# A change to a kernel

A Trainium2 kernel in raw Bass. Each change is traced through the code before it is run; then its result is given, and at the end why.

## The inputs

From the reference program:

~~~python
kernel_name = 'mk_prb_d1_jaxref_r8_9ae71d'
_drawn_inputs = setup_inputs
def setup_inputs(seed: int=0):
    np.random.seed(seed)
    _w = jnp.asarray
    def _L0_attn_setup():
        import jax, jax.numpy as jnp
        import numpy as np
        IN_DIM = 128
        OUT_DIM = 128
        key = jax.random.key(seed)
        ks = jax.random.split(key, 7)
        B, S = (4, 256)
        x = jax.random.normal(ks[0], (B, S, IN_DIM), dtype=jnp.float32)
        s = 1.0 / np.sqrt(IN_DIM)
        Wk = jax.random.uniform(ks[1], (OUT_DIM, IN_DIM), minval=-s, maxval=s, dtype=jnp.float32)
        Wq = jax.random.uniform(ks[2], (OUT_DIM, IN_DIM), minval=-s, maxval=s, dtype=jnp.float32)
        Wv = jax.random.uniform(ks[3], (OUT_DIM, IN_DIM), minval=-s, maxval=s, dtype=jnp.float32)
        bk = jax.random.uniform(ks[4], (OUT_DIM,), minval=-s, maxval=s, dtype=jnp.float32)
        bq = jax.random.uniform(ks[5], (OUT_DIM,), minval=-s, maxval=s, dtype=jnp.float32)
        bv = jax.random.uniform(ks[6], (OUT_DIM,), minval=-s, maxval=s, dtype=jnp.float32)
        return {'x': x, 'Wk': Wk, 'bk': bk, 'Wq': Wq, 'bq': bq, 'Wv': Wv, 'bv': bv}
    _L0_attn_in = _L0_attn_setup()
    def _L0_ffn_setup():
        import jax, jax.numpy as jnp
        import numpy as np
        D_MODEL = 128
        D_HIDDEN = 512
        NUM_BANKS = 16
        NUM_SELECTED = 2
        key = jax.random.key(seed)
        ks = jax.random.split(key, 7)
        s = 0.02
        return {'tensor': jax.random.normal(ks[0], (4, 128, D_MODEL), dtype=jnp.float32), 'Wr': jax.random.normal(ks[1], (D_MODEL, NUM_BANKS), dtype=jnp.float32) * s, 'br': jnp.zeros((NUM_BANKS,), dtype=jnp.float32), 'W1': jax.random.normal(ks[2], (NUM_BANKS, D_MODEL, D_HIDDEN), dtype=jnp.float32) * s, 'b1': jnp.zeros((NUM_BANKS, D_HIDDEN), dtype=jnp.float32), 'W2': jax.random.normal(ks[3], (NUM_BANKS, D_HIDDEN, D_MODEL), dtype=jnp.float32) * s, 'b2': jnp.zeros((NUM_BANKS, D_MODEL), dtype=jnp.float32)}
    _L0_ffn_in = _L0_ffn_setup()
    _d = {'L0_attn_x': _L0_attn_in['x'], 'L0_attn_Wk': _L0_attn_in['Wk'], 'L0_attn_bk': _L0_attn_in['bk'], 'L0_attn_Wq': _L0_attn_in['Wq'], 'L0_attn_bq': _L0_attn_in['bq'], 'L0_attn_Wv': _L0_attn_in['Wv'], 'L0_attn_bv': _L0_attn_in['bv'], 'L0_ffn_Wr': _L0_ffn_in['Wr'], 'L0_ffn_br': _L0_ffn_in['br'], 'L0_ffn_W1': _L0_ffn_in['W1'], 'L0_ffn_b1': _L0_ffn_in['b1'], 'L0_ffn_W2': _L0_ffn_in['W2'], 'L0_ffn_b2': _L0_ffn_in['b2']}
    _x0 = _d['L0_attn_x']
    _d['L0_attn_x'] = jax.random.normal(jax.random.fold_in(jax.random.key(seed), 1), (2, 1024, 128), dtype=_x0.dtype)
    del _x0
    return _d
def setup_inputs(seed=0):
    import zlib
    import numpy as np
    out = dict(_drawn_inputs(seed))
    spreads = {'L0_ffn_br': (0.0, 0.617), 'L0_ffn_b1': (0.0, 0.8), 'L0_ffn_b2': (0.0, 0.621)}
    factors = {'L0_attn_bk': 64.0,
     'L0_attn_bq': 30.672,
     'L0_ffn_Wr': 3.811,
     'L0_ffn_W1': 7.095,
     'L0_ffn_W2': 5.466,
     'L0_attn_Wq': 3.09}
    for name, (base, spread) in spreads.items():
        noise = np.random.default_rng([zlib.crc32(name.encode()), seed]).standard_normal(out[name].shape)
        drawn = base * np.exp(spread * noise) if base else spread * noise
        out[name] = jnp.asarray(drawn.astype(out[name].dtype))
    for name, factor in factors.items():
        out[name] = (out[name] * factor).astype(out[name].dtype)
    return out
~~~

## The kernel

This version passes the check below. Parts that the changes do not touch are left out, as marked.

~~~python
import itertools
from contextlib import ExitStack
import concourse.bass as bass
from concourse import mybir
ALU = mybir.AluOpType
ACT = mybir.ActivationFunctionType
AX = mybir.AxisListType
F32 = mybir.dt.float32
F16 = mybir.dt.float16
BF16 = mybir.dt.bfloat16
I32 = mybir.dt.int32
U32 = mybir.dt.uint32
P = 128
HUGE = 3.0e38
def attention_and_top2_experts(nc, x, Wk, bk, Wq, bq, Wv, bv, Wr, br, W1, b1, W2, b2, out):
    B, S, D = x.shape
    E = Wr.shape[1]
    HID = W1.shape[2]
    K = 2
    NT = B * S // P
    TB = S // P
    NCH = HID // P
    TILES = K * NT + E - 1
    EPS = 1e-5
    SCALE = float(D) ** -0.5
    G = 4
    NG = NT // G
    TOP = 8
    assert D == P and HID == NCH * P and E <= 16
    ROW = D + 2
    TILE_COLS = TILES + 1
    LOST = 1 << 20
    WG = 4
    NW = E // WG
    NHB, NYB, NXS, NPB = 3, 6, 4, 4
    AHEAD = 3
    CLOSE = 5
    XG = [0, 1, 2, 3, 4, 8, 12, 24, 36, TILES]
    PG = [0, 4, 8, 12, 24, 36, TILES]
    IDS = 12
    IN_WORD = 6
    WORDS = TILE_COLS // IN_WORD
    assert WORDS * IN_WORD == TILE_COLS
    NYL = 8
    TYL = NT // NYL
    NDIAG = NT // 2
    NPE = NDIAG // TYL
    LAST = 2
    FIRST, SECOND = 4, 6
    WARM_UP = 7
    ACT_TILES = [(0,), (0, 1), (0, 1), (0, 1)]
    POOL_TILES = [(1,), (2, 3), (), ()]
    DVE_TILES = [(2, 3), (), (2, 3), (2, 3)]
    GATES = 13
    DIAGS = GATES + 4
    ADDS = [GATES + 5 + 2 * g for g in range(NG)]
    VR = D + E
    REGION = B * S + P
    slots_dram = nc.dram_tensor("slots_dram", (E * REGION, ROW), I32).ap()
    pairs_dram = nc.dram_tensor("pairs_dram", (NT * P * K, D), F32).ap()
    with ExitStack() as ctx:
        def sb(name, shape, dt):
            return ctx.enter_context(nc.sbuf_tensor(name, shape, dt))
        def sem(name):
            return ctx.enter_context(nc.semaphore(name))
        xin = sb("xin", [P, NT, D], F32)
        rows = sb("rows", [P, NT, ROW], F32)
        xT = sb("xT", [P, NT * P], F32)
        qT = sb("qT", [P, NT * P], F32)
        kT = sb("kT", [P, NT * P], F32)
# ... lines 71 to 118 left out
        erow = sb("erow", [P, 2 * TILE_COLS + E + NYB], I32)
        sent_of = sb("sent_of", [P, 2, NYB], F32)
        sixteens = sb("sixteens", [P, IN_WORD], F32)
        weighted = sb("weighted", [P, WORDS, IN_WORD], F32)
# ... lines 123 to 126 left out
        floored = sb("floored", [P, E], F32)
# ... lines 128 to 136 left out
        rsum = sb("rsum", [P, NT], F32)
        rinv = sb("rinv", [P, NT], F32)
        tick = sb("tick", [P, 2, 480], F32)
        loaded = sb("loaded", [P, 1], F32)
        slots = sb("slots", [P, TILES, ROW], F32)
        slots_i = slots[:, :, :].rearrange("p t c -> p (t c)").bitcast(I32).rearrange("p (t c) -> p t c", t=TILES)
        flat_slots = slots[:, :, :].rearrange("p t c -> p (t c)")
        assert NT * K * D <= (E - 1) * HID
        pairs = w2[:, :, :].rearrange("p e h -> p (e h)")[:, 0:NT * K * D].rearrange("p (t k d) -> p t k d", k=K, d=D)
        rows_u = rows[:, :, :].rearrange("p t c -> p (t c)").bitcast(U32).rearrange("p (t c) -> p t c", t=NT)
        rows_i = rows[:, :, :].rearrange("p t c -> p (t c)").bitcast(I32).rearrange("p (t c) -> p t c", t=NT)
        taken = [0]
        def early(n):
            a = taken[0]
            taken[0] += n
            assert taken[0] <= TILES * ROW
            return flat_slots[:, a:a + n]
        def early_f16(n):
            return early(n // 2).bitcast(F16)
        blank = early(ROW)
        stats = early(NT * 6).rearrange("p (t c) -> p t c", t=NT)
        before = early_f16(P)
        ones16 = early_f16(P)
        wqkv = early(3 * D).rearrange("p (n d) -> p n d", n=3)
        wqkT = early(2 * D).rearrange("p (n d) -> p n d", n=2)
        wvr = early(VR)
        pick = early(NT * TOP).bitcast(U32).rearrange("p (t n) -> p t n", n=TOP)
        pos = early(NT * E).rearrange("p (t e) -> p t e", e=E)
        keep = early_f16(E * G).rearrange("p (e t) -> p e t", e=E)
        chosen = early_f16(E * NT).rearrange("p (g e t) -> p g e t", g=NG, e=E)
        sofar = early_f16(E * NT).rearrange("p (g e t) -> p g e t", g=NG, e=E)
        hid_w, xslot_w = NHB * HID, NXS * D
        assert hid_w + xslot_w <= NT * P
        hid = xT[:, 0:hid_w].rearrange("p (s h) -> p s h", s=NHB)
        xslot = xT[:, hid_w:hid_w + xslot_w].bitcast(F16).rearrange("p (s a d) -> p s a d", s=NXS, a=2)
        diag = [a[:, :].rearrange("p (t s) -> p t s", s=P) for a in (qT, kT)]
        w1lo = w1[:, :, :].rearrange("p e h -> p (e h)").bitcast(F16).rearrange("p (e h) -> p e h", e=2 * E)
        pS = [ctx.enter_context(nc.psum_tensor(f"pS{n}", [P, 1024], F32)) for n in range(2)]
        pT = [ctx.enter_context(nc.psum_tensor(f"pT{n}", [P, 512], F32)) for n in range(2)]
        pOO = ctx.enter_context(nc.psum_tensor("pOO", [P, 1024], F32))
        pO = [pOO[:, 512 * n:512 * n + 512] for n in range(2)]
        def pA(n):
            return pS[n % 4 // 2][:, 512 * (n % 2):512 * (n % 2) + 512]
        def values_of(g):
            both = pS[1] if g == 1 else pOO
            return both[:, :].rearrange("p (a c) -> p a c", a=2)[:, :, 0:2 * VR].rearrange("p a (b c) -> p a b c", b=2)
        def pQ(n):
            return pA(n % 2) if n < NG else pA(1 if n == NG + 1 else 3)
        x_in = [sem(f"x_in{g}") for g in range(NG)]
        wv_in = sem("wv_in")
        wr_in = sem("wr_in")
        wqk_in = sem("wqk_in")
        brb_in = sem("brb_in")
        bqk_in = sem("bqk_in")
# ... lines 191 to 218 left out
        lg_read = sem("lg_read")
        total_read = sem("total_read")
        sofar_done = sem("sofar_done")
        ranks_done = sem("ranks_done")
        slotrow_done = sem("slotrow_done")
        spread_done = sem("spread_done")
        erow_made = sem("erow_made")
        erow_done = sem("erow_done")
        words_done = sem("words_done")
# ... lines 228 to 232 left out
        v_copied = sem("v_copied")
# ... lines 234 to 236 left out
        scale_done = sem("scale_done")
# ... lines 238 to 247 left out
        o_done = sem("o_done")
        o_read = sem("o_read")
# ... lines 250 to 267 left out
        def summed(c):
            return TYL * c + (c == NPE - 1), TYL * c + TYL
        def sums_of(c):
            return pA(TILES + c)[:, 0:TYL * D]
        def words_on(engine):
            _, got = nc.values_load_multi_w_load_instructions(
                words[0:1, :], engines=[engine], min_val=0, max_val=16 ** IN_WORD - 1,
                skip_runtime_bounds_check_because="sums of numbers below 16")
            return got
        def expert_of(got, j):
            return got[j // IN_WORD] // 16 ** (j % IN_WORD) % 16
        def groups_until(t):
            return sum(-(-(u % TB + 1) // G) for u in range(t))
        def chunk_of(j):
            return [n for n, a in enumerate(XG) if a <= j][-1]
        SQUARES = {0: (0,), 1: (1,), 2: (2,), 3: (3, 4), 4: (5, 6), 5: (7, 8), 6: (9, 10, 11), 7: (12, 13, 14, 15)}
        HIGH = {12: (0, 1), 13: (2,), 14: (3, 4)}
        LOW = {13: (0, 1)}
        HIGH_LATE = {j: (j + 5,) for j in range(E - 5)}
        LOW_LATE = {j: (j + 3,) for j in range(E - 3)}
        ORDER = [n for i in range(NPE) for n in (NPE + i, i)]
        DONE = [NPE] + [n for i in range(1, NPE) for n in (NPE + i, i - 1)] + [NPE - 1]
        @block.sync
        def _(sp):
            def load_x(g):
                sp.dma_start(xin[:, G * g:G * g + G, :], x_v[:, G * g:G * g + G, :]).then_inc(x_in[g], 16)
            load_x(0)
            load_x(1)
            sp.dma_start(wqkv[:, 2, :], Wv).then_inc(wv_in, 16)
            sp.dma_start(wvr[:, D:VR], Wr).then_inc(wr_in, 16)
            sp.dma_start(wqkv[:, 0, :], Wq).then_inc(wqk_in, 16)
            sp.dma_start(wqkv[:, 1, :], Wk).then_inc(wqk_in, 16)
# ... lines 300 to 314 left out
            def rows_from(a, z):
                for b in range(a, z, IDS):
                    _, got = nc.values_load_multi_w_load_instructions(
                        erow[0:1, b:min(b + IDS, z)], engines=[mybir.EngineType.SP], min_val=0, max_val=E * REGION - P,
                        skip_runtime_bounds_check_because="the rows of the experts' regions")
                    yield from got
            sp.wait_ge(erow_done, 1)
            sp.wait_ge(blank_made, 1)
            for row in rows_from(2 * TILE_COLS, 2 * TILE_COLS + E):
                sp.dma_start(slots_dram[bass.ds(row, P), :], blank.bitcast(I32)).then_inc(blank_sent, 16)
            first_rows = list(rows_from(TILE_COLS, TILE_COLS + IDS))
            sp.wait_ge(proj_done, 2 * NG)
            sp.wait_ge(values_done, NG)
            sp.wait_ge(slotrow_done, NG)
            sp.wait_ge(blank_sent, 16 * E)
            sp.wait_ge(rows_sent, 16 * K * NT)
# ... lines 331 to 340 left out
            for n, c in enumerate(DONE):
                here = slice(TYL * c, TYL * c + TYL)
                sp.wait_ge(res_done, n + 1)
                sp.dma_start(out_v[:, here, :], xin[:, here, :]).then_inc(out_sent, 16)
            for n in range(NYB):
                sp.wait_ge(y_sent[n], 16 * len(range(n, TILES, NYB)))
            sp.wait_ge(out_sent, 16 * NYL)
        @block.gpsimd
        def _(pool):
            made = [0]
            def step(ins):
                made[0] += 1
                ins.then_inc(pool_step, 1)
                pool.wait_ge(pool_step, made[0])
# ... lines 355 to 383 left out
            def normalise(g):
                pool.wait_ge(nbias_done, g + 1)
                for t in (G * g + i for i in POOL_TILES[g]):
                    ins = pool.tensor_scalar(rows[:, t, 0:D], xin[:, t, :], rstd[:, t:t + 1], nbias[:, t:t + 1],
                                             ALU.mult, ALU.add)
                ins.then_inc(xn_pool, 1)
            normalise(0)
            normalise(1)
            pool.wait_ge(xn_pool, 2)
            for g in range(NG):
                pool.wait_ge(xn_act, g + 1)
                pool.wait_ge(xn_dve, max(g, 1))
                pool.wait_ge(slotrow_done, g + 1)
                for k, t in itertools.product(range(K), range(G * g, G * g + G)):
                    pool.indirect_dma_start(slots_dram, bass.IndirectOffsetOnAxis(ap=slotrow[:, k, t:t + 1], axis=0),
                                            rows_i[:, t, :], None).then_inc(rows_sent, 16)
                    step(pool.memset(tick[:, 0, 0:256], 0.0))
            for j in range(TILES):
                if j in PG:
                    pool.wait_ge(pair_done, PG.index(j) + 1)
                pool.wait_ge(y_done, j + 1)
                pool.indirect_dma_start(pairs_dram, bass.IndirectOffsetOnAxis(ap=pair[:, j:j + 1], axis=0),
                                        ybuf[:, j % NYB, :], None, bounds_check=NT * P * K - 1,
                                        oob_is_err=False).then_inc(y_sent[j % NYB], 16)
                if j < TILES - CLOSE:
                    if j >= 2:
                        pool.wait_ge(room_made, j - 1)
                    pool.memset(tick[:, j % 2, :], 0.0).then_inc(room_made, 1)
        @block.scalar
        def _(act):
            act.wait_ge(ident_made, 1)
            def std_of(g):
                act.wait_ge(var_done, g + 1)
                nc.scalar.activation(std[:, G * g:G * g + G], mv[:, G * g:G * g + G, 1], ACT.Sqrt,
                                     bias=epsc[:, :]).then_inc(std_done, 1)
            def normalise(g):
                act.wait_ge(nbias_done, g + 1)
                for t in (G * g + i for i in ACT_TILES[g]):
                    ins = nc.scalar.activation(rows[:, t, 0:D], xin[:, t, :], ACT.Identity, bias=nbias[:, t:t + 1],
                                               scale=rstd[:, t:t + 1])
                ins.then_inc(xn_act, 1)
            def xT_copy(g):
                act.wait_ge(xT_done, g + 1)
                nc.scalar.copy(xT[:, G * P * g:G * P * (g + 1)], pT[g % 2][:, :]).then_inc(xT_copied, 1)
            def v_copy(g):
                act.wait_ge(lg_read, g + 1)
                nc.scalar.copy(v[:, G * g:G * g + G, :].rearrange("p (a b) d -> p a b d", b=2),
                               values_of(g)[:, :, :, 0:D]).then_inc(v_copied, 1)
            def qk_copy(n):
                g, which = n // 2, n % 2
                act.wait_ge(proj_done, n + 1)
                nc.scalar.activation((qT, kT)[which][:, G * P * g:G * P * (g + 1)], pQ(n), ACT.Identity,
                                     bias=bqk[:, which:which + 1]).then_inc(qk_copied, 1)
# ... lines 437 to 461 left out
            def squares(e):
                act.wait_ge(w1_in[e // WG], 16)
                nc.scalar.activation(w1hi[:, e, :], w1[:, e, :], ACT.Square,
                                     accum_out=sumsq[:, e:e + 1]).then_inc(sq_done, 1)
            def exponentials():
                act.wait_ge(gap_done, 1)
                nc.scalar.activation(ex[:, :, :], ex[:, :, :], ACT.Exp)
                nc.scalar.activation(gap[:, :], gap[:, :], ACT.Exp).then_inc(ex_done, 1)
            def high(e):
                act.wait_ge(scale_done, 1)
                nc.scalar.activation(w1hi[:, e, :], w1[:, e, :], ACT.Copy,
                                     scale=wscale[:, e:e + 1]).then_inc(whi_done, 1)
            def softmax(t):
                n = (t % TB + 1) * P
                act.wait_ge(max_done, t + 1)
                if t >= 2:
                    act.wait_ge(pt_done, groups_until(t - 1))
                nc.scalar.activation(probs[:, t % 2, 0:n], pS[t % 2][:, 0:n], ACT.Exp, bias=negm[:, t:t + 1],
                                     scale=-1.0, accum_out=rsum[:, t:t + 1]).then_inc(exp_done, 1)
            def probsT_copy(t):
                u = groups_until(t)
                n = min(t % TB + 1, G) * P
                act.wait_ge(pt_done, u + 1)
                if t >= 2:
                    act.wait_ge(o_done, t - 1)
                nc.scalar.copy(probsT[t % 2][:, 0, 0:n], pT[0][:, 0:n]).then_inc(pt_act, 1)
            softmax(0)
# ... lines 489 to 494 left out
            for t in range(NT - 1):
# ... lines 496 to 502 left out
                for e in HIGH.get(t, ()):
                    high(e)
            act.wait_ge(words_done, 1)
            act.wait_ge(tables_done, 1)
            got = words_on(mybir.EngineType.Activation)
# ... lines 508 to 530 left out
        def _(dve):
            made = [0]
            def step(ins):
                made[0] += 1
                ins.then_inc(dve_step, 1)
                dve.wait_ge(dve_step, made[0])
            def moments(g):
                dve.wait_ge(x_in[g], 16)
                for t in range(G * g, G * g + G):
                    ins = dve.bn_stats(stats[:, t, :], xin[:, t, :])
                step(ins)
                for t in range(G * g, G * g + G):
                    ins = dve.bn_aggr(mv[:, t, :], stats[:, t, :])
                ins.then_inc(var_done, 1)
            def inverse_std(g):
                here = slice(G * g, G * g + G)
                dve.wait_ge(std_done, g + 1)
                step(dve.reciprocal(rstd[:, here], std[:, here]))
                dve.scalar_tensor_tensor(out=nbias[:, here], in0=mv[:, here, 0], scalar=-1.0, in1=rstd[:, here],
                                         op0=ALU.mult, op1=ALU.mult).then_inc(nbias_done, 1)
            def normalise(g):
                dve.wait_ge(nbias_done, g + 1)
                for t in (G * g + i for i in DVE_TILES[g]):
                    ins = dve.tensor_scalar(rows[:, t, 0:D], xin[:, t, :], rstd[:, t:t + 1], nbias[:, t:t + 1],
                                            ALU.mult, ALU.add)
                ins.then_inc(xn_dve, 1)
            def logits(g):
                here = slice(G * g, G * g + G)
                dve.wait_ge(values_done, g + 1)
                dve.tensor_tensor(lg[:, here, :].rearrange("p (a b) e -> p a b e", b=2), values_of(g)[:, :, :, D:VR],
                                  brb[:, None, None, :].broadcast_to([P, 2, 2, E]), ALU.add).then_inc(lg_read, 1)
            def largest(g):
                tiles = range(G * g, G * g + G)
                dve.wait_ge(lg_read, g + 1)
                for t in tiles:
                    ins = dve.max(top[:, t, :], lg[:, t, :])
                step(ins)
                for t in tiles:
                    ins = dve.max_index(pick[:, t, :], top[:, t, :], lg[:, t, :])
                step(ins)
            def choose(g):
                here = slice(G * g, G * g + G)
                dve.tensor_tensor(rows_u[:, here, D + 1], pick[:, here, 0], pick[:, here, 0], ALU.bitwise_or)
                for k in range(K):
                    ins = dve.tensor_tensor(oh[:, k, here, :], expert_no[:, None, :].broadcast_to([P, G, E]),
                                            pick[:, here, k:k + 1].broadcast_to([P, G, E]), ALU.is_equal)
                step(ins)
                step(dve.tensor_tensor(chosen[:, g, :, :].rearrange("p e t -> p t e"), oh[:, 0, here, :],
                                       oh[:, 1, here, :], ALU.add))
                dve.tensor_tensor_scan(flat(sofar[:, g, :, :]), flat(keep[:, :, :]), flat(chosen[:, g, :, :]), 0.0,
                                       ALU.mult, ALU.add).then_inc(sofar_done, 1)
            def rank(g):
                here = slice(G * g, G * g + G)
                dve.wait_ge(ranks_done, g + 1)
                bank = pO[1]
                step(dve.tensor_tensor(base[:, :], bank[:, 0:E], regions[:, 0, :], ALU.add))
                if g == NG - 1:
                    dve.tensor_copy(total[:, :], bank[:, E:2 * E]).then_inc(total_read, 1)
                dve.wait_ge(sofar_done, g + 1)
                step(dve.tensor_tensor(pos[:, here, :], sofar[:, g, :, :].rearrange("p e t -> p t e"),
                                       base[:, None, :].broadcast_to([P, G, E]), ALU.add))
                step(dve.tensor_tensor(at[:, :, here, :], oh[:, :, here, :],
                                       pos[:, None, here, :].broadcast_to([P, K, G, E]), ALU.mult))
                with nc.allow_low_precision(reason="whole numbers"):
                    dve.tensor_reduce(slotrow[:, :, here], at[:, :, here, :], AX.X, ALU.add).then_inc(slotrow_done, 1)
            def flat(a):
                return a.rearrange("p e t -> p (e t)")
            for n in range(IN_WORD):
                dve.memset(sixteens[:, n:n + 1], float(16 ** n))
            moments(0)
# ... lines 601 to 607 left out
            logits(0)
            largest(0)
            choose(0)
            inverse_std(2)
            rank(0)
            normalise(2)
            logits(1)
            moments(3)
            largest(1)
            inverse_std(3)
            normalise(3)
            logits(2)
            choose(1)
            def tiles_of_experts():
                dve.wait_ge(total_read, 1)
                step(dve.tensor_scalar(tiles_of[:, 0, :], total[:, :], 1.0 / P, 0.5 - 1.0 / (2 * P), ALU.mult, ALU.add))
                step(dve.tensor_scalar(tiles_of[:, 1, :], tiles_of[:, 0, :], 0.75, float(1 << 23), ALU.max, ALU.add))
                step(dve.tensor_scalar(tiles_of[:, 0, :], tiles_of[:, 1, :], -float(1 << 23), None, ALU.add))
                step(dve.tensor_tensor_scan(cum[:, :], ones[:, 0:E], tiles_of[:, 0, :], 0.0, ALU.mult, ALU.add))
                step(dve.tensor_tensor(start[:, :], cum[:, :], tiles_of[:, 0, :], ALU.subtract))
            def sent_tiles():
                step(dve.tensor_scalar(sent_of[:, 0, :], expert_no[:, 0:NYB], cum[:, E - 1:E], None, ALU.subtract))
                step(dve.tensor_scalar(sent_of[:, 1, :], sent_of[:, 0, :], -1.0 / NYB, 0.5 - 1.0 / (2 * NYB),
                                       ALU.mult, ALU.add))
                step(dve.tensor_scalar(sent_of[:, 0, :], sent_of[:, 1, :], float(1 << 23), None, ALU.add))
                dve.tensor_scalar(erow[:, 2 * TILE_COLS + E:2 * TILE_COLS + E + NYB], sent_of[:, 0, :],
                                  -float(1 << 23), 16.0, ALU.add, ALU.mult).then_inc(sent_done, 1)
            def experts_of_tiles():
                dve.tensor_tensor(erow[:, 2 * TILE_COLS:2 * TILE_COLS + E], total[:, :], regions[:, 1, :], ALU.add)
                dve.tensor_scalar(limit[:, :], total[:, E - 1:E], float((E - 1) * REGION), None, ALU.add)
                step(dve.tensor_tensor(past[:, :], cum[:, :], tileno[:, 0:1].broadcast_to([P, E]), ALU.is_le))
                step(dve.tensor_reduce(expertf[:, :], past[:, :], AX.X, ALU.add))
                step(dve.tensor_scalar(expertf[:, :], expertf[:, :], float(E - 1), None, ALU.min))
                step(dve.tensor_tensor(own[:, :], expert_no[:, :], expertf[:, 0:1].broadcast_to([P, E]), ALU.is_equal))
                step(dve.tensor_tensor(starts[:, :], own[:, :], start[:, :], ALU.mult))
                step(dve.tensor_reduce(row0[:, :], starts[:, :], AX.X, ALU.add))
            def first_rows():
                step(dve.scalar_tensor_tensor(out=rowf[:, 0:1], in0=expertf[:, :], scalar=float(REGION), in1=tilerow[:, :],
                                              op0=ALU.mult, op1=ALU.add))
                step(dve.scalar_tensor_tensor(out=rowf[:, 1:2], in0=row0[:, :], scalar=-float(P), in1=rowf[:, 0:1],
                                              op0=ALU.mult, op1=ALU.add))
                step(dve.tensor_tensor(row0[:, :], rowf[:, 1:2], limit[:, :], ALU.min))
                dve.tensor_tensor(spread[:, 0, :], ident[:, 0:TILE_COLS], expertf[:, 0:1].broadcast_to([P, TILE_COLS]),
                                  ALU.mult)
                dve.tensor_tensor(spread[:, 1, :], ident[:, 0:TILE_COLS], row0[:, 0:1].broadcast_to([P, TILE_COLS]),
                                  ALU.mult).then_inc(spread_done, 1)
            def rows_of_tiles():
                dve.wait_ge(erow_made, 1)
                step(dve.tensor_tensor(weighted[:, :, :], pO[1][:, 0:TILE_COLS].rearrange("p (w n) -> p w n", n=IN_WORD),
                                       sixteens[:, None, :].broadcast_to([P, WORDS, IN_WORD]), ALU.mult))
                with nc.allow_low_precision(reason="whole numbers below 2 to the 24"):
                    dve.tensor_reduce(words[:, :], weighted[:, :, :], AX.X, ALU.add).then_inc(words_done, 1)
                dve.tensor_copy(erow[:, 0:2 * TILE_COLS], pO[1][:, 0:2 * TILE_COLS]).then_inc(erow_done, 1)
            def gaps():
                dve.tensor_tensor(ex[:, :, :], lg[:, :, :], top[:, :, 0:1].broadcast_to([P, NT, E]), ALU.subtract)
                dve.tensor_tensor(gap[:, :], top[:, :, 1], top[:, :, 0], ALU.subtract).then_inc(gap_done, 1)
            def gates():
                dve.wait_ge(ex_done, 1)
                step(dve.tensor_reduce(exsum[:, :], ex[:, :, :], AX.X, ALU.add))
                step(dve.reciprocal(gate[:, 0, :], exsum[:, :]))
                dve.tensor_tensor(gate[:, 1, :], gate[:, 0, :], gap[:, :], ALU.mult).then_inc(gates_done, 1)
            def tables():
                dve.wait_ge(scale_done, 1)
                dve.wait_ge(b1_in, 16)
                dve.tensor_scalar(unscale[:, :].bitcast(I32), wscale[:, :].bitcast(I32), -1.0, float(254 << 23),
                                  ALU.mult, ALU.add)
                dve.tensor_tensor(b1t[:, :, :], b1raw[:, :, :], wscale[:, :, None].broadcast_to([P, E, NCH]),
                                  ALU.mult).then_inc(tables_done, 1)
            def scales():
                dve.wait_ge(sums_done, 1)
                step(dve.tensor_scalar(floored[:, :], pO[1][:, 0:E], 2.0 ** -100, None, ALU.max))
                step(dve.tensor_scalar(expo[:, :], floored[:, :].bitcast(I32), 1, None, ALU.logical_shift_right))
                step(dve.tensor_scalar(expo2[:, :], expo[:, :], float(127 << 22), None, ALU.add))
                step(dve.tensor_scalar(pw[:, :], expo2[:, :], 0xFF << 23, None, ALU.bitwise_and))
                dve.tensor_scalar(wscale[:, :].bitcast(I32), pw[:, :], -1.0, float((254 + 13) << 23), ALU.mult,
                                  ALU.add).then_inc(scale_done, 1)
            def low(e):
                dve.wait_ge(whi_done, e + 1)
                dve.wait_ge(scale_done, 1)
                dve.scalar_tensor_tensor(out=w1lo[:, 2 * e, :], in0=w1[:, e, :], scalar=wscale[:, e:e + 1],
                                         in1=w1hi[:, e, :], op0=ALU.mult, op1=ALU.subtract).then_inc(wlo_done, 1)
            def row_max(t):
                n = (t % TB + 1) * P
                dve.wait_ge(s_done, t + 1)
                dve.tensor_tensor_reduce(out=pS[t % 2][:, 0:n], in0=pS[t % 2][:, 0:n], in1=causal[:, S - n:],
                                         scale=-SCALE, scalar=HUGE, op0=ALU.add, op1=ALU.min,
                                         accum_out=negm[:, t:t + 1]).then_inc(max_done, 1)
            def probsT_copy(t):
                if t % TB + 1 > G:
                    n = (t % TB + 1 - G) * P
                    dve.wait_ge(pt_done, groups_until(t) + 2)
                    if t >= 2:
                        dve.wait_ge(o_done, t - 1)
                    dve.tensor_copy(probsT[t % 2][:, 1, 0:n], pT[1][:, 0:n]).then_inc(pt_dve, 1)
            def inverse_sum(t):
                dve.wait_ge(exp_done, t + 1)
                dve.reciprocal(rinv[:, t:t + 1], rsum[:, t:t + 1]).then_inc(rinv_done, 1)
            def attended(t):
                dve.wait_ge(rinv_done, t + 1)
                dve.wait_ge(o_done, t + 1)
                dve.scalar_tensor_tensor(out=xin[:, t, :], in0=pO[t == NT - 1][:, 0:D], scalar=rinv[:, t:t + 1],
                                         in1=xin[:, t, :], op0=ALU.mult, op1=ALU.add).then_inc(o_read, 1)
            row_max(0)
            row_max(1)
            logits(3)
            largest(2)
            probsT_copy(0)
            row_max(2)
            choose(2)
            for t in range(NT - 1):
                if t >= 1:
                    inverse_sum(t - 1)
                    attended(t - 1)
                probsT_copy(t + 1)
                if t == 7:
                    first_rows()
                if t + 3 < NT:
                    row_max(t + 3)
                if t == 0:
                    rank(1)
                if t == 1:
                    rank(2)
                if t == 2:
                    largest(3)
                if t == 4:
                    choose(3)
                if t == 5:
                    rank(3)
                    tiles_of_experts()
                if t == 6:
                    experts_of_tiles()
                if t == 7:
                    rows_of_tiles()
                if t == 11:
                    scales()
                if t == 12:
                    tables()
                for e in LOW.get(t, ()):
                    low(e)
            for t in range(NT - LAST, NT):
                inverse_sum(t)
            attended(NT - 2)
            low(2)
            def pairs_of(n):
                here = slice(PG[n], PG[n + 1])
                for m, a in enumerate(XG[:-1]):
                    if PG[n] <= a < PG[n + 1]:
                        dve.wait_ge(slots_in[m], 16 * (XG[m + 1] - a))
                step(dve.tensor_tensor(second[:, here], slots_i[:, here, D + 1], erow[:, here], ALU.not_equal))
                dve.tensor_tensor(pair[:, here], slots_i[:, here, D], second[:, here],
                                  ALU.bitwise_or).then_inc(pair_done, 1)
            def slot_parts(j):
                dve.wait_ge(xs_done, j + 1)
                if j >= NXS:
                    dve.wait_ge(l1_done, j - NXS + 1)
                step(dve.tensor_copy(xslot[:, j % NXS, 0, :], pT[j % 2][:, 0:D]))
                dve.tensor_tensor(xslot[:, j % NXS, 1, :], pT[j % 2][:, 0:D], xslot[:, j % NXS, 0, :],
                                  ALU.subtract).then_inc(xs_lo, 1)
            def y_of(j):
                e = dve.snap(expert_of(got, j), min_val=0, max_val=E - 1)
                factor = unscale[:, bass.ds(e, 1)]
                bias = b2t[:, bass.ds(e, 1), :].rearrange("p a d -> p (a d)")
                dve.lower_ap(factor)
                dve.lower_ap(bias)
                dve.wait_ge(l2_done, j + 1)
                if j >= NYB:
                    dve.wait_ge(y_sent[j % NYB], 16 * (j // NYB))
                dve.scalar_tensor_tensor(out=ybuf[:, j % NYB, :], in0=pO[j % 2][:, 0:D], scalar=factor, in1=bias,
                                         op0=ALU.mult, op1=ALU.add).then_inc(y_done, 1)
            def add_bias(g):
                here = slice(G * g, G * g + G)
                dve.tensor_tensor(xin[:, here, :], xin[:, here, :], bvt[:, None, :].broadcast_to([P, G, D]),
                                  ALU.add).then_inc(biased, 1)
            dve.wait_ge(erow_done, 1)
            dve.wait_ge(words_done, 1)
            got = words_on(mybir.EngineType.DVE)
            slot_parts(0)
# ... lines 785 to 788 left out
            dve.wait_ge(bv_in, 16)
            dve.wait_ge(o_read, NT)
            for j in range(TILES):
                if j >= 2:
# ... lines 793 to 811 left out
            def combine(c, tiles):
                dve.wait_ge(pairs_in[c], 16)
                for t in tiles:
                    ins = dve.scalar_tensor_tensor(out=xin[:, t, :], in0=pairs[:, t, 0, :], scalar=gate[:, 0, t:t + 1],
                                                   in1=xin[:, t, :], op0=ALU.mult, op1=ALU.add)
                step(ins)
                for t in tiles:
                    ins = dve.scalar_tensor_tensor(out=xin[:, t, :], in0=pairs[:, t, 1, :], scalar=gate[:, 1, t:t + 1],
                                                   in1=xin[:, t, :], op0=ALU.mult, op1=ALU.add)
                return ins
            def add_sums(c):
                a, z = summed(c)
                dve.wait_ge(sum_done, c + 1)
                dve.tensor_tensor(xin[:, a:z, :], sums_of(c)[:, 0:(z - a) * D].rearrange("p (t d) -> p t d", d=D),
                                  xin[:, a:z, :], ALU.add).then_inc(res_done, 1)
            dve.wait_ge(biased, NG)
            for i in range(NPE):
                combine(NPE + i, range(TYL * (NPE + i), TYL * (NPE + i) + TYL)).then_inc(res_done, 1)
# ... lines 830 to 835 left out
        def _(pe):
            pe.wait_ge(ident_made, 1)
            def keep_busy(n):
                for _ in range(n):
                    pe.matmul(pA(0)[:, 0:P], ident[:, :], ident[:, :], start=True, stop=True)
            def x_transposes(g):
                pe.wait_ge(xn_act, g + 1)
                pe.wait_ge(xn_pool, min(g + 1, 2))
                pe.wait_ge(xn_dve, max(g, 1))
                if g >= 2:
                    pe.wait_ge(xT_copied, g - 1)
                for i in range(G):
                    ins = pe.transpose(pT[g % 2][:, i * P:(i + 1) * P], rows[:, G * g + i, 0:D], ident[:, :])
                ins.then_inc(xT_done, 1)
            def values(g):
                pe.wait_ge(xT_copied, g + 1)
                if g == 0:
                    pe.wait_ge(wr_in, 16)
                    pe.wait_ge(wT_copied, 1)
                if g >= 2:
                    pe.wait_ge(v_copied, 1 if g == 2 else g)
                if g == 2:
                    pe.wait_ge(slotrow_done, 1)
                for i in range(G):
                    t = G * g + i
                    ins = pe.matmul(values_of(g)[:, i // 2, i % 2, :], xT[:, t * P:(t + 1) * P], wvr, start=True, stop=True)
                ins.then_inc(values_done, 1)
            def ranks(g):
                pe.wait_ge(sofar_done, g + 1)
                pe.wait_ge(v_copied, 1 if g == 0 else NG)
                if g >= 1:
                    pe.wait_ge(slotrow_done, g)
                bank = pO[1]
                counts = [sofar[:, n, :, G - 1] for n in range(g + 1)]
                for n in range(g):
                    pe.matmul(bank[:, 0:E], ones16[:, :], counts[n], start=(n == 0), stop=False)
                ins = pe.matmul(bank[:, 0:E], before[:, :], counts[g], start=(g == 0), stop=True)
                if g == NG - 1:
                    for n in range(NG):
                        ins = pe.matmul(bank[:, E:2 * E], ones16[:, :], counts[n], start=(n == 0), stop=(n == g))
                ins.then_inc(ranks_done, 1)
            def project_qk(n):
                g, which = n // 2, n % 2
                if n in (2, 3):
                    pe.wait_ge(qk_copied, n - 1)
                if n == 5:
                    pe.wait_ge(qk_copied, 4)
                if n >= 6:
                    pe.wait_ge(qk_copied, 5 if n == 6 else 7)
                pe.matmul(pQ(n), wqkT[:, which, :], xT[:, G * P * g:G * P * (g + 1)], start=True,
                          stop=True).then_inc(proj_done, 1)
# ... lines 887 to 900 left out
            pe.wait_ge(consts, 1)
            ranks(0)
            values(1)
            project_qk(2)
# ... lines 905 to 907 left out
            x_transposes(3)
            def tile_rows(bank):
                pe.wait_ge(spread_done, 1)
                pe.matmul(bank[:, 0:2 * TILE_COLS], ones[:, :], spread[:, :, :].rearrange("p n t -> p (n t)"),
                          start=True, stop=True).then_inc(erow_made, 1)
            def weight_sums(bank):
                pe.wait_ge(sq_done, E)
                pe.matmul(bank[:, 0:E], ones[:, :], sumsq[:, :], start=True, stop=True).then_inc(sums_done, 1)
            def scores(t):
                n = (t % TB + 1) * P
                if t >= 2:
                    pe.wait_ge(exp_done, t - 1)
                if t == 0:
                    pe.wait_ge(qk_copied, 3)
                if t == 1:
                    pe.wait_ge(v_copied, 2)
                if t in (G, G + 1):
                    pe.wait_ge(qk_copied, 6 if t == G else 8)
                at = t // TB * S
                for a in range(0, n, 512):
                    z = min(a + 512, n)
                    ins = pe.matmul(pS[t % 2][:, a:z], qT[:, t * P:(t + 1) * P], kT[:, at + a:at + z],
                                    start=True, stop=True)
                ins.then_inc(s_done, 1)
            def probs_transposes(t):
                pe.wait_ge(exp_done, t + 1)
                if t >= 1:
                    pe.wait_ge(pt_act, t)
                    second = sum(u % TB + 1 > G for u in range(t))
                    if second:
                        pe.wait_ge(pt_dve, second)
                for a in range(0, t % TB + 1, G):
                    for j in range(a, min(a + G, t % TB + 1)):
                        ins = pe.transpose(pT[a // G][:, (j - a) * P:(j - a + 1) * P],
                                           probs[:, t % 2, j * P:(j + 1) * P], ident[:, :])
                    ins.then_inc(pt_done, 1)
            def attend(t):
                i = t % TB
                pe.wait_ge(pt_act, t + 1)
                if i + 1 > G:
                    pe.wait_ge(pt_dve, sum(u % TB + 1 > G for u in range(t + 1)))
                if t >= 1:
                    pe.wait_ge(o_read, t)
                else:
                    pe.wait_ge(v_copied, NG)
                weigh(t, 0, i + 1).then_inc(o_done, 1)
            def weigh(t, a, z):
                i = t % TB
                bank = pO[t == NT - 1]
                for j in range(a, z):
                    ins = pe.matmul(bank[:, 0:D], probsT[t % 2][:, j // G, j % G * P:(j % G + 1) * P],
                                    v[:, t // TB * TB + j, :], start=(j == 0), stop=(j == i))
                return ins
            def carry(t):
                bank = pO[1]
                if t < 2:
                    ranks(t + 1)
                if t == 5:
                    ranks(3)
                if t == 7:
                    pe.wait_ge(total_read, 1)
                    tile_rows(bank)
                if t == 10:
                    pe.wait_ge(erow_done, 1)
                    weight_sums(bank)
            scores(0)
            scores(1)
            values(3)
            project_qk(4)
            probs_transposes(0)
            scores(2)
            project_qk(5)
            for t in range(NT - 1):
                probs_transposes(t + 1)
                if t + 3 < NT:
                    scores(t + 3)
                if t < 2:
                    project_qk(6 + t)
                if t < NT - LAST:
                    attend(t)
                carry(t)
            ids = {}
            def slot_transpose(j):
                if j in XG:
                    n = XG.index(j)
                    pe.wait_ge(slots_in[n], 16 * (XG[n + 1] - XG[n]))
                if j < 2:
                    pe.wait_ge(pt_act, NT)
                    pe.wait_ge(pt_dve, sum(u % TB + 1 > G for u in range(NT)))
                else:
                    pe.wait_ge(xs_lo, j - 1)
                pe.transpose(pT[j % 2][:, 0:D], slots[:, j, 0:D], ident[:, :]).then_inc(xs_done, 1)
            w1lo_of = w1[:, :, :].rearrange("p e h -> p (e h)").bitcast(F16).rearrange("p (e h) -> p e h", e=E)
            def first_weights(j, c):
                return [w[:, bass.ds(ids[j], 1), c:HID:NCH].rearrange("p a h -> p (a h)") for w in (w1hi, w1lo_of)]
            def second_weights(r, c):
                return w2[:, bass.ds(ids[r], 1), c * P:(c + 1) * P].rearrange("p a h -> p (a h)")
            def addresses(j):
                if j < TILES:
                    ids[j] = pe.snap(expert_of(got, j), min_val=0, max_val=E - 1)
                    for c in range(NCH):
                        for w in first_weights(j, c):
                            pe.lower_ap(w, for_matmul_weights=True)
                if j >= 2:
                    for c in range(NCH):
                        pe.lower_ap(second_weights(j - 2, c))
            def hidden(j):
                pe.wait_ge(xs_lo, j + 1)
                pe.wait_ge(wlo_done, min(j, E - 1) + 1)
                if j >= NPB:
                    pe.wait_ge(relu_done, j - NPB + 1)
                else:
                    pe.wait_ge(exp_done, NT)
                x_hi, x_lo = xslot[:, j % NXS, 0, :], xslot[:, j % NXS, 1, :]
# ... lines 1022 to 1028 left out
            def result(r):
                pe.wait_ge(relu_done, r + 1)
                if r >= 2:
                    pe.wait_ge(y_done, r - 1)
                else:
                    pe.wait_ge(o_read, NT)
                    pe.wait_ge(scale_done, 1)
                for c in range(NCH):
                    ins = pe.matmul(pO[r % 2][:, 0:D], hid[:, r % NHB, c * P:(c + 1) * P], second_weights(r, c),
                                    start=(c == 0), stop=(c == NCH - 1))
                ins.then_inc(l2_done, 1)
            for n in range(NW):
                pe.wait_ge(w2_in[n], 16)
            pe.wait_ge(words_done, 1)
            got = words_on(mybir.EngineType.PE)
            attend(NT - 2)
            addresses(0)
            pe.wait_ge(pt_act, NT)
            pe.wait_ge(pt_dve, sum(u % TB + 1 > G for u in range(NT)))
            pe.wait_ge(scale_done, 1)
            weigh(NT - 1, 0, FIRST)
            addresses(1)
            addresses(2)
            slot_transpose(0)
            weigh(NT - 1, FIRST, SECOND)
            slot_transpose(1)
            weigh(NT - 1, SECOND, TB).then_inc(o_done, 1)
            for j in range(TILES):
                if j == TILES - 1:
                    result(j - 2)
                hidden(j)
                if 2 <= j < TILES - 1:
                    result(j - 2)
                for i in range(j + AHEAD if j else 2, min(j + AHEAD + 1, TILES)):
                    slot_transpose(i)
                if j >= 2:
# ... lines 1065 to 1079 left out
_INS = ["L0_attn_x", "L0_attn_Wk", "L0_attn_bk", "L0_attn_Wq", "L0_attn_bq", "L0_attn_Wv", "L0_attn_bv",
        "L0_ffn_Wr", "L0_ffn_br", "L0_ffn_W1", "L0_ffn_b1", "L0_ffn_W2", "L0_ffn_b2"]
def kernel(**inputs):
# ... lines 1083 to 1088 left out
    for name in _INS:
        a = np.ascontiguousarray(inputs[name])
        arrays[f"in_{name}"] = a
        args.append(nc.dram_tensor(f"in_{name}", a.shape, mb.dt.from_np(a.dtype), kind="ExternalInput").ap())
    out = nc.dram_tensor("out_0", inputs["L0_attn_x"].shape, F32, kind="ExternalOutput").ap()
# ... lines 1094 to 1097 left out
~~~

## The check

Each version is built for the chip and then run in the instruction-level simulator with its race detector on. The run must end, and the outputs must be finite and agree with the reference within bounds. A version can fail by a data race, a semaphore race, a deadlock, NaN or inf, wrong values, a read of memory that it has not written, or a refusal by the build. The simulator fills memory that was never written with NaN and refuses most reads of bytes that still belong to an earlier tile. The race detector takes semaphore waits and drains, with what follows from them, as order. Queue order serves between TensorE's matmuls and transposes, except in the row-tile case below; on another engine it does not order a compute instruction's write after an earlier compute instruction's read, whatever the distance. It also counts as data races, when nothing orders them, two engines on one PSUM bank and 32-partition quadrant, reads included; two matmuls from different row tiles of one tiling mode into one bank and quadrant; and two Pool instructions in which different Q7 cores both read or both write the same 16 partitions, the cores being counted from each operand's start partition. A wait on an engine's compute instruction covers its earlier compute instructions. Most reads of SBUF or PSUM bytes last written under another tensor's name are refused, padding included.

## Change 1, to the kernel above

~~~diff
--- before.py
+++ after.py
@@ -55,6 +55,8 @@
     DIAGS = GATES + 4
     ADDS = [GATES + 5 + 2 * g for g in range(NG)]
     VR = D + E
+    BESIDE = 2 * VR
+    assert BESIDE + 2 * TILE_COLS <= 512
     REGION = B * S + P
     slots_dram = nc.dram_tensor("slots_dram", (E * REGION, ROW), I32).ap()
     pairs_dram = nc.dram_tensor("pairs_dram", (NT * P * K, D), F32).ap()
@@ -175,6 +177,7 @@
         pT = [ctx.enter_context(nc.psum_tensor(f"pT{n}", [P, 512], F32)) for n in range(2)]
         pOO = ctx.enter_context(nc.psum_tensor("pOO", [P, 1024], F32))
         pO = [pOO[:, 512 * n:512 * n + 512] for n in range(2)]
+        pR = pO[1][:, BESIDE:512]
         def pA(n):
             return pS[n % 4 // 2][:, 512 * (n % 2):512 * (n % 2) + 512]
         def values_of(g):
@@ -397,7 +400,6 @@
                 for k, t in itertools.product(range(K), range(G * g, G * g + G)):
                     pool.indirect_dma_start(slots_dram, bass.IndirectOffsetOnAxis(ap=slotrow[:, k, t:t + 1], axis=0),
                                             rows_i[:, t, :], None).then_inc(rows_sent, 16)
-                    step(pool.memset(tick[:, 0, 0:256], 0.0))
             for j in range(TILES):
                 if j in PG:
                     pool.wait_ge(pair_done, PG.index(j) + 1)
@@ -582,7 +584,7 @@
             def rank(g):
                 here = slice(G * g, G * g + G)
                 dve.wait_ge(ranks_done, g + 1)
-                bank = pO[1]
+                bank = pR
                 step(dve.tensor_tensor(base[:, :], bank[:, 0:E], regions[:, 0, :], ALU.add))
                 if g == NG - 1:
                     dve.tensor_copy(total[:, :], bank[:, E:2 * E]).then_inc(total_read, 1)
@@ -653,11 +655,11 @@
                                   ALU.mult).then_inc(spread_done, 1)
             def rows_of_tiles():
                 dve.wait_ge(erow_made, 1)
-                step(dve.tensor_tensor(weighted[:, :, :], pO[1][:, 0:TILE_COLS].rearrange("p (w n) -> p w n", n=IN_WORD),
+                step(dve.tensor_tensor(weighted[:, :, :], pR[:, 0:TILE_COLS].rearrange("p (w n) -> p w n", n=IN_WORD),
                                        sixteens[:, None, :].broadcast_to([P, WORDS, IN_WORD]), ALU.mult))
                 with nc.allow_low_precision(reason="whole numbers below 2 to the 24"):
                     dve.tensor_reduce(words[:, :], weighted[:, :, :], AX.X, ALU.add).then_inc(words_done, 1)
-                dve.tensor_copy(erow[:, 0:2 * TILE_COLS], pO[1][:, 0:2 * TILE_COLS]).then_inc(erow_done, 1)
+                dve.tensor_copy(erow[:, 0:2 * TILE_COLS], pR[:, 0:2 * TILE_COLS]).then_inc(erow_done, 1)
             def gaps():
                 dve.tensor_tensor(ex[:, :, :], lg[:, :, :], top[:, :, 0:1].broadcast_to([P, NT, E]), ALU.subtract)
                 dve.tensor_tensor(gap[:, :], top[:, :, 1], top[:, :, 0], ALU.subtract).then_inc(gap_done, 1)
@@ -675,7 +677,7 @@
                                   ALU.mult).then_inc(tables_done, 1)
             def scales():
                 dve.wait_ge(sums_done, 1)
-                step(dve.tensor_scalar(floored[:, :], pO[1][:, 0:E], 2.0 ** -100, None, ALU.max))
+                step(dve.tensor_scalar(floored[:, :], pR[:, 0:E], 2.0 ** -100, None, ALU.max))
                 step(dve.tensor_scalar(expo[:, :], floored[:, :].bitcast(I32), 1, None, ALU.logical_shift_right))
                 step(dve.tensor_scalar(expo2[:, :], expo[:, :], float(127 << 22), None, ALU.add))
                 step(dve.tensor_scalar(pw[:, :], expo2[:, :], 0xFF << 23, None, ALU.bitwise_and))
@@ -705,10 +707,11 @@
             def attended(t):
                 dve.wait_ge(rinv_done, t + 1)
                 dve.wait_ge(o_done, t + 1)
-                dve.scalar_tensor_tensor(out=xin[:, t, :], in0=pO[t == NT - 1][:, 0:D], scalar=rinv[:, t:t + 1],
+                dve.scalar_tensor_tensor(out=xin[:, t, :], in0=pO[t % 2][:, 0:D], scalar=rinv[:, t:t + 1],
                                          in1=xin[:, t, :], op0=ALU.mult, op1=ALU.add).then_inc(o_read, 1)
             row_max(0)
             row_max(1)
+            rank(1)
             logits(3)
             largest(2)
             probsT_copy(0)
@@ -723,8 +726,6 @@
                     first_rows()
                 if t + 3 < NT:
                     row_max(t + 3)
-                if t == 0:
-                    rank(1)
                 if t == 1:
                     rank(2)
                 if t == 2:
@@ -854,18 +855,15 @@
                     pe.wait_ge(wT_copied, 1)
                 if g >= 2:
                     pe.wait_ge(v_copied, 1 if g == 2 else g)
-                if g == 2:
-                    pe.wait_ge(slotrow_done, 1)
                 for i in range(G):
                     t = G * g + i
                     ins = pe.matmul(values_of(g)[:, i // 2, i % 2, :], xT[:, t * P:(t + 1) * P], wvr, start=True, stop=True)
                 ins.then_inc(values_done, 1)
             def ranks(g):
                 pe.wait_ge(sofar_done, g + 1)
-                pe.wait_ge(v_copied, 1 if g == 0 else NG)
                 if g >= 1:
                     pe.wait_ge(slotrow_done, g)
-                bank = pO[1]
+                bank = pR
                 counts = [sofar[:, n, :, G - 1] for n in range(g + 1)]
                 for n in range(g):
                     pe.matmul(bank[:, 0:E], ones16[:, :], counts[n], start=(n == 0), stop=False)
@@ -946,22 +944,22 @@
                 pe.wait_ge(pt_act, t + 1)
                 if i + 1 > G:
                     pe.wait_ge(pt_dve, sum(u % TB + 1 > G for u in range(t + 1)))
-                if t >= 1:
-                    pe.wait_ge(o_read, t)
+                if t >= 2:
+                    pe.wait_ge(o_read, t - 1)
                 else:
                     pe.wait_ge(v_copied, NG)
                 weigh(t, 0, i + 1).then_inc(o_done, 1)
             def weigh(t, a, z):
                 i = t % TB
-                bank = pO[t == NT - 1]
+                bank = pO[t % 2]
                 for j in range(a, z):
                     ins = pe.matmul(bank[:, 0:D], probsT[t % 2][:, j // G, j % G * P:(j % G + 1) * P],
                                     v[:, t // TB * TB + j, :], start=(j == 0), stop=(j == i))
                 return ins
             def carry(t):
-                bank = pO[1]
-                if t < 2:
-                    ranks(t + 1)
+                bank = pR
+                if t == 1:
+                    ranks(2)
                 if t == 5:
                     ranks(3)
                 if t == 7:
@@ -972,6 +970,7 @@
                     weight_sums(bank)
             scores(0)
             scores(1)
+            ranks(1)
             values(3)
             project_qk(4)
             probs_transposes(0)
@@ -1045,7 +1044,7 @@
             addresses(0)
             pe.wait_ge(pt_act, NT)
             pe.wait_ge(pt_dve, sum(u % TB + 1 > G for u in range(NT)))
-            pe.wait_ge(scale_done, 1)
+            pe.wait_ge(o_read, NT - 2)
             weigh(NT - 1, 0, FIRST)
             addresses(1)
             addresses(2)
~~~

### Trace

1. The hunks in order:
 - Constants: `BESIDE = 2 * VR`, with an assert.
 - PSUM: `pR = pO[1][:, BESIDE:512]`, a view of the second bank of `pOO`.
 - Pool: the `step(pool.memset(tick...))` after each scatter is removed.
 - DVE `rank`: reads `pR`.
 - DVE `rows_of_tiles`: reads `pR`.
 - DVE `scales`: reads `pR`.
 - DVE `attended`: reads `pO[t % 2]`; `rank(1)` now follows `row_max(1)`, before `logits(3)`.
 - DVE loop: `rank(1)` at t == 0 is removed.
 - PE `values`: loses `slotrow_done` at g == 2. PE `ranks` loses `v_copied` and writes `pR`.
 - PE `attend`: waits `o_read` t - 1 from t = 2. `weigh` alternates banks. `carry` uses `pR` and no longer issues `ranks(1)`.
 - PE prologue: `ranks(1)` sits between `scores(1)` and `values(3)`.
 - PE tail: `scale_done` is replaced by `o_read >= NT - 2`.

2. Sizes. D = 128 and E = 16 give VR = 144 and BESIDE = 288. TILES = 2*16 + 15 = 47, TILE_COLS = 48. 288 + 96 = 384 <= 512, so the assert holds. `pR` is 224 columns wide; the widest use is 96. The values occupy columns 0:288 and `attend` 0:128. No column is shared, but `pR` is in the same 2 KiB bank as `pO[1]` on all four quadrants. The Trainium skill's PSUM page says that TensorE writing a bank and quadrant while VectorE or ScalarE reads it collides even on disjoint columns. Each removed wait must therefore be judged by bank.

3. Accumulation bits. Does `start=True` in one group damage another in bank 1? `ranks`, `tile_rows` and `weight_sums` each run as unbroken groups. The values are single matmuls. The split group `weigh(15, ...)` has only `slot_transpose` in `pT` between its parts. `first_mm` clears bits and not data, so finished columns survive. No wrong sums arise here.

4. Pool. `step` raises `made[0]` and waits on its own count, so dropping calls shifts both sides together. Scatter sources stay covered by `xn_*` and `slotrow_done`, and `sp.wait_ge(rows_sent, 16 * K * NT)` still counts 32 DMAs. The race does not depend on the filler memset. Whether the ring has space without spacing is not settled by the printed lines.

5. `values(2)` without `slotrow_done`. DVE `rank(0)` reads bank 1 and `values(2)` writes it. `values(2)` needs `xT_copied` 3, hence `xT_done` 3, hence `x_transposes(2)`, which waits `xn_dve` >= 2. `DVE_TILES[1]` is empty, so if group 1 signals nothing the second increment is `normalise(2)`, issued after `rank(0)`. The visible list has `rank(0)` then `normalise(2)`; lines 601 to 607 are left out. As far as printed, this pair is ordered.

6. `ranks(0)` without `v_copied` 1. It waits `sofar_done` 1, which covers DVE `logits(0)`. ACT `v_copy(0)` waits only `lg_read` 1 and reads columns 0:128 and 144:272 of bank 1. No printed PE wait covers it. Lines 887 to 900 and the ACT order are left out, so this pair remains open.

7. `ranks(1)` likewise. PE `scores(1)` waits `v_copied` 2, while `v_copy(2)` is the third. `sofar_done` 2 covers `logits(2)` but not the ACT read. `qk_copied` 3 might cover it, depending on hidden ACT order. Open as well.

8. `values(3)` directly after `ranks(1)`. PE order is `scores(0)`, `scores(1)`, `ranks(1)`, `values(3)`. `ranks(1)` raises `ranks_done` to 2; DVE `rank(1)` then runs `step(dve.tensor_tensor(base[:, :], bank[:, 0:E], ...))`, reading bank 1. Meanwhile `values(3)` writes both halves of `pOO`, bank 1 for i = 2, 3. Which wait holds it behind that read? It waits `xT_copied` 4, which follows `x_transposes(3)`, and `v_copied` 3, which follows `lg_read` 3, that is `logits(2)`. `logits(2)` and `choose(1)` precede `rank(1)` on DVE. `x_transposes(3)` waits `xn_dve` 3, `normalise(3)`, also before `rank(1)`. Neither reaches the read, and `slotrow_done` 2 is not awaited until `ranks(2)`. PE write against DVE read on one bank, unordered: a PSUM bank conflict. Formerly `ranks(1)` came in `carry(0)`, after `values(3)`, and waited `v_copied` NG.

9. Does the new `rank(1)` place deadlock? DVE waits `ranks_done` 2. PE reaches `ranks(1)` needing `sofar_done` 2 and `slotrow_done` 1, both earlier on DVE, plus `v_copied` 2 and `qk_copied` 3, which stem from earlier groups. No cycle appears.

10. Early `attend` trips. `attend(1)` writes bank 1 after `v_copied` 4, which implies `logits(3)` and so `rank(1)`. `ranks(2)` in `carry(1)` precedes DVE `rank(2)`, and `attended(1)` follows at t = 2. `attend(3)` waits `o_read` 2, covering `rank(2)`. The same holds for `ranks(3)`: `attend(7)` waits `o_read` 6, `attended(5)`, behind `rank(3)`. For `tile_rows`, `attended(7)` follows `rows_of_tiles`, and `attend(9)` waits `o_read` 8. These close.

11. t = 10 breaks that pattern. `attend(10)` waits `o_read` 9, covering `attended(8)`. `weight_sums` waits `erow_done` and `sq_done`, then writes bank 1. `attended(9)` (o_read 10) reads `pO[1]`. Through ACT, `exp_done` 12 needs `max_done` 12, `row_max(11)`, issued at DVE t = 8, before `attended(9)`. No printed line orders them: a second conflict.

12. t = 11. `scales()` reads `pR` after `attended(10)`. PE `attend(11)` writes bank 1 having waited `o_read` 10, which is `attended(9)`. `exp_done` 13 leads to `row_max(12)`, at DVE t = 9. The read in `scales` is not covered: a third conflict.

13. Tail. `weigh(15, 0, FIRST)` waits `o_read` 14, `attended(13)`, the last bank 1 reader before it, and `scales` precedes that on DVE. `attended(14)` reads bank 0, and `result(0)` waits `o_read` NT. The removed `scale_done` is covered.

14. Weighing. Operands stay legal, space is unchanged and values would probably be right. The likeliest fault on the printed lines is `values(3)` writing bank 1 beside the DVE read in `rank(1)`, with two more of the same kind at t = 10 and 11. `ranks(0)` against `v_copy(0)` may be met sooner and is the same kind. The forecast is that the race detector reports a PSUM bank conflict.

Verdict before the run: it fails with a data race (chance of passing: 3 in 100).

### Result

The version failed with a data race.

~~~text
PsumBankConflict: PSUM bank conflict (core 0): PE WRITE(pOO) and the earlier Activation READ(pOO) both use PSUM bank 7, partitions 0-31, and nothing orders them: the earlier instruction is Activation instruction #11 and engine PE is only synchronized with Activation instructions through #9.
Prior Instruction I-1074 : ACT TensorCopy wait:S[lg_read]>=1 out=[dt.float32@v_set:[[2048, 128], [1, 512]]] in=[dt.float32@pOO_set:[[1024, 128], [512, 2], [144, 2], [1, 128]]]  update:S[v_copied]++1
Current Instruction I-4446 :  PE Matmult wait:S[sofar_done]>=1 out=[dt.float32@pOO_set+800:[[1024, 128], [1, 16]]] in=[dt.float16@slots_set+3367:[[12220, 128], [4, 16]], dt.float16@slots_set+452:[[12220, 128], [1, 128]]] start_tensor_calc=True stop_tensor_calc=True tile_size=(128, 128) tile_position=(0, 0)  update:S[ranks_done]++1
~~~

## Trying a fix

Step 6 names it: PE `ranks(0)` (I-4446), unordered after ACT `v_copy(0)` (I-1074, instruction #11, PE synchronized through #9), in bank 7. `ranks` needs its `v_copied` wait: 1, then 3. Steps 8, 11 and 12 need `slotrow_done` 2 in `values(3)` and `weight_sums` at t = 11.

~~~diff
--- before.py
+++ after.py
@@ -856,4 +856,6 @@
                 if g >= 2:
                     pe.wait_ge(v_copied, 1 if g == 2 else g)
+                if g == 3:
+                    pe.wait_ge(slotrow_done, 2)
                 for i in range(G):
                     t = G * g + i
@@ -862,4 +864,5 @@
             def ranks(g):
                 pe.wait_ge(sofar_done, g + 1)
+                pe.wait_ge(v_copied, min(2 * g + 1, NG))
                 if g >= 1:
                     pe.wait_ge(slotrow_done, g)
@@ -966,5 +969,5 @@
                     pe.wait_ge(total_read, 1)
                     tile_rows(bank)
-                if t == 10:
+                if t == 11:
                     pe.wait_ge(erow_done, 1)
                     weight_sums(bank)
~~~

The ACT copies now precede `ranks(0)` and `ranks(1)`, and `rank(1)` precedes `values(3)`. At t = 11, `attend(11)` has waited for `attended(9)`, while `scales` precedes `attended(11)`, which `attend(13)` awaits. The printed waits form no cycle: `v_copied` 3 follows `logits(2)`, which precedes `rank(1)` on DVE, and `slotrow_done` 2 follows `ranks(1)`, which precedes `values(3)` on PE. The main risks are left-out ACT lines and the Pool descriptor ring, now that the memsets between scatters are gone. A pass is more likely than not. Chance of passing: 77 in 100.

The patched version passed the check.

The run confirms that the patched version passes, which no chip has run; no hunk was tested alone. The patch cures the fault: the writes now follow the reads. It gives up the overlap of `values(3)` with `rank(1)`, and `weight_sums` comes one tile later. The try's statement that steps 11 and 12 need `weight_sums` at t = 11 is too strong: `o_read` 10 before it and `scale_done` before `attend(11)` would also order those pairs.

## Why change 1 failed

The check's rule decides the case, and the Trainium skill's PSUM page gives the same one: accesses are kept apart by bank and quadrant, so disjoint columns do not help. Before the change, `pe.wait_ge(v_copied, 1 if g == 0 else NG)` protected the copies.

A chip would be harmed if the two overlap: the PSUM page reports error 1004 for a TensorE write beside a ScalarE read of one bank and quadrant, and colliding reads mostly get wrong data.

The trace in hindsight. The forecast was right, but step 8 decided it through a different pair, `values(3)` against `rank(1)`. The reported pair stood in step 6, left open because lines 887 to 900 and the ACT order are left out; the result settles it as a conflict.

No printed line orders the pairs of steps 8, 11 and 12, and for steps 11 and 12 part of the ACT loop is left out. No run reported these pairs: the failing run stopped earlier, and the patched version orders all three. Step 7's pair stays open for the failing version; the patched version waits `v_copied` 3 there. Step 4's doubt about the missing memset is settled for the simulator only, since the patched version lacks it too. Step 5 rested partly on left-out lines, and the pass agrees with it, as the patched version adds no wait to `values(2)`.

To carry over. When a wait is dropped because two uses of a PSUM bank now have disjoint columns, list every access that another engine still makes to that bank in the same quadrants, ScalarE copies included. Then find a wait, direct or through other engines, that orders each access itself, not merely the instruction that released it.
